# A change to a kernel

A Trainium2 kernel in Tile. Each change is traced through the code before it is run; then its result is given, and at the end why.

## The inputs

From the reference program:

~~~python
kernel_name = 'mk_adaln_attn_ffn_d1_seqx_r4_3b4c06'
~~~

The reference program's inputs, by name, type and shape:

~~~text
x: float32 [32, 64, 1024]
itok_B_0_2: int32 [32]
itok_B_0_7: int32 [32]
L0_cond_W: float32 [1024, 1024]
L0_cond_lora_A: float32 [5, 1024, 32]
L0_cond_lora_B_w: float32 [1024, 32]
L0_attn_w_qkv: float32 [1536, 1024]
L0_attn_b_qkv: float32 [1536]
L0_attn_w_o: float32 [1024, 1024]
L0_attn_b_o: float32 [1024]
L0_cond2_W: float32 [1024, 1024]
L0_cond2_Wr: float32 [8, 1024]
L0_cond2_A: float32 [8, 16, 1024]
L0_cond2_B: float32 [8, 1024, 16]
L0_ffn_W_base: float32 [1024, 1024]
L0_ffn_b_base: float32 [1024]
L0_ffn_W_router: float32 [8, 1024]
L0_ffn_A: float32 [8, 16, 1024]
L0_ffn_B: float32 [8, 1024, 16]
~~~

## The kernel

This version passes the check below.

~~~python
import math
from contextlib import ExitStack
from functools import partial
import numpy as np
import concourse.bacc as bacc
import concourse.bass as bass
import concourse.tile as tile
from concourse import mybir
from concourse._compat import with_exitstack
from concourse.bass_utils import run_bass_kernel_spmd
F32 = mybir.dt.float32
I32 = mybir.dt.int32
AF = mybir.ActivationFunctionType
ALU = mybir.AluOpType
AX = mybir.AxisListType
P = 128
D = 1024
KC = D // P
B, S = 32, 64
T = B * S
HD, NH, NKV = 32, 32, 8
E, R = 8, 16
NL, LR = 5, 32
TH = T // 2
BH = TH // S
NT = TH // P
NS = TH // 512
BS = 512 // S
WG = 256
NQ = D + 2 * NKV * HD
NF = D + E * R + E
SCALE = 1.0 / math.sqrt(HD)
_C = {}
_n = 0
for _name, _w in (
    ("ident", P),
    ("cos", S),
    ("sin", S),
    ("mask", S),
    ("parts", 2 * E),
    ("stack", P),
    ("em8", E),
    ("row", 1),
    ("biases", 10 + 2 * KC),
    ("bv", NKV * HD),
):
    _C[_name] = slice(_n, _n + _w)
    _n += _w
NCONST = _n
def constants():
    c = np.zeros((P, NCONST), np.float32)
    p = np.arange(P)
    c[:, _C["ident"]] = np.eye(P)
    inv = np.float32(1.0) / np.float32(10000.0) ** (np.arange(0, HD, 2, dtype=np.float32) / np.float32(HD))
    ang = np.arange(S, dtype=np.float32)[None, :] * inv.astype(np.float32)[(p % HD) // 2][:, None]
    c[:, _C["cos"]] = np.cos(ang)
    c[:, _C["sin"]] = np.sin(ang) * np.where(p % 2 == 0, -1.0, 1.0)[:, None]
    c[:, _C["mask"]] = np.where(np.arange(S)[None, :] <= (p % S)[:, None], 0.0, -1e20)
    c[:, _C["parts"]] = (p % 32)[:, None] == np.arange(2 * E)[None, :]
    c[:, _C["stack"]] = (p % LR)[:, None] == (p % LR)[None, :]
    c[:, _C["em8"]] = np.arange(E) - E
    c[:, _C["row"]] = p[:, None]
    return c
@with_exitstack
def block_kernel(ctx: ExitStack, tc: tile.TileContext, a, out: bass.AP):
    nc = tc.nc
    PSUM = bass.MemoryType.PSUM
    const = ctx.enter_context(tc.tile_pool(name="const", bufs=1))
    xp = ctx.enter_context(tc.tile_pool(name="xp", bufs=1))
    wp = ctx.enter_context(tc.tile_pool(name="wp", bufs=2))
    scratch = ctx.enter_context(tc.tile_pool(name="scratch", bufs=1, space=bass.MemoryType.DRAM))
    tp = ctx.enter_context(tc.tile_pool(name="tp", bufs=11))
    sm = ctx.enter_context(tc.tile_pool(name="sm", bufs=4))
    psum = ctx.enter_context(tc.tile_pool(name="psum", bufs=5, space=PSUM))
    def ps_tile(name):
        return psum.tile([P, 512], F32, tag="ps", name=name)
    def group_bank(name):
        return psum.tile([P, 512], F32, tag="bank", name=name, bufs=3)
    def tmp(name):
        return tp.tile([P, 512], F32, tag="t", name=name)
    def small(name):
        return sm.tile([P, NT, E], F32, tag="small", name=name, bufs=12)
    cst = const.tile([P, NCONST], F32, tag="consts", name="consts")
    ident, parts = cst[:, _C["ident"]], cst[:, _C["parts"]]
    stack = cst[:, _C["stack"]]
    cos, sin = cst[:, _C["cos"]], cst[:, _C["sin"]]
    mask = cst[:, _C["mask"]]
    em8, row = cst[:, _C["em8"]], cst[:, _C["row"]]
    biases, bv = cst[:, _C["biases"]], cst[:, _C["bv"]]
    index = const.tile([P, B + B // 2], I32, tag="index", name="index")
    def load_x(hf):
        t = [xp.tile([P, TH], F32, tag=f"x{kc}", name=f"x{kc}_{hf}") for kc in range(KC)]
        for kc in range(KC):
            nc.sync.dma_start(t[kc], a["xT"][kc, :, hf * TH : (hf + 1) * TH])
        return t
    in_order = ctx.enter_context(ExitStack())
    in_order.enter_context(
        tc.manual_schedule(
            engines={mybir.EngineType.SP, mybir.EngineType.PE, mybir.EngineType.DVE}
        )
    )
    bqk, bo, bb = biases[:, 0:10], biases[:, 10 : 10 + KC], biases[:, 10 + KC :]
    lab = const.tile([P, B], F32, tag="lab", name="lab")
    wrap = const.tile([P, B], F32, tag="wrap", name="wrap")
    rows_of = const.tile([P, B], I32, tag="rows_of", name="rows_of")
    lang = const.tile([P, B // 2], F32, tag="lang", name="lang")
    lbias = const.tile([P, B // 2, E], F32, tag="lbias", name="lbias")
    def labels_and_languages():
        nc.vector.tensor_copy(lab, index[:, :B])
        nc.vector.tensor_scalar(wrap, lab, 0.0, float(NL), ALU.is_lt, ALU.mult)
        nc.vector.tensor_add(lab, lab, wrap)
        nc.vector.tensor_scalar(lab, lab, 0.0, float(NL - 1), ALU.max, ALU.min)
        nc.vector.tensor_scalar(lab, lab, float(P), row, ALU.mult, ALU.add)
        nc.vector.tensor_copy(rows_of, lab)
        nc.vector.tensor_copy(lang, index[:, B:])
        nc.vector.tensor_scalar(lang, lang, float(E), None, ALU.subtract)
        nc.vector.tensor_tensor(
            lbias,
            em8.unsqueeze(1).to_broadcast([P, B // 2, E]),
            lang.unsqueeze(2).to_broadcast([P, B // 2, E]),
            ALU.is_equal,
        )
        nc.vector.tensor_scalar(lbias, lbias, 5.0, None, ALU.mult)
    H = KC // 2
    def by_sequence(m):
        return m.rearrange("p (b t) -> p b t", t=S)
    def weight_sums(w, name, s=None):
        h = w.shape[1] // 2
        a11, a12 = w[:, :h, :P], w[:, h:, :P]
        a21, a22 = w[:, :h, P:], w[:, h:, P:]
        if s is None:
            s = wp.tile([P, 4, h, P], F32, tag="s", name=f"s_{name}")
        nc.gpsimd.tensor_add(s[:, 0], a21, a22)
        nc.gpsimd.tensor_sub(s[:, 1], s[:, 0], a11)
        nc.gpsimd.tensor_sub(s[:, 2], a11, a21)
        nc.gpsimd.tensor_sub(s[:, 3], a12, s[:, 1])
        return s
    def column_sums(t, b, cols, which=range(4)):
        t1, t2, t3, t4 = (None if x is None else cols(x) for x in t)
        for j in which:
            if j == 0:
                nc.vector.tensor_sub(t1, b(0, 1), b(0, 0))
            elif j == 1:
                nc.vector.tensor_sub(t2, b(1, 1), t1)
            elif j == 2:
                nc.vector.tensor_sub(t3, b(1, 1), b(0, 1))
            else:
                nc.vector.tensor_sub(t4, b(1, 0), t2)
    class Columns:
        def __init__(self, b, n, h, tiles):
            self.b, self.n, self.h, self.tiles = b, n, h, tiles
        def make(self, kc, which=range(4)):
            whole = len(self.b(kc, 0).shape) == 2
            column_sums(
                [t and t[kc] for t in self.tiles],
                lambda i, c: self.b(i * self.h + kc, c),
                lambda t: t[:, : self.n] if whole else by_sequence(t),
                which,
            )
        def __call__(self, j, kc):
            return self.tiles[j][kc][:, : self.n]
    def columns(name, pool, b, n, h=H):
        tiles = [pool.tile([P, h, 512], F32, tag=f"sum{j}", name=f"sum{j}_{name}") for j in range(4)]
        return Columns(b, n, h, [[t[:, kc, :] for kc in range(h)] for t in tiles])
    def all_column_sums(name, pool, b, n):
        t = columns(name, pool, b, n)
        for j in range(4):
            for kc in range(H):
                t.make(kc, (j,))
        return t
    class Group:
        def __init__(self, name, w, s, t, out, extra=None, known=None, bank=group_bank, late=False):
            self.name, self.out, self.extra, self.known, self.late = name, out, extra, known, late
            self.n, self.b, self.new = t.n, t.b, bank
            h = self.h = w.shape[1] // 2
            self.weights = {"11": w[:, :h, :P], "12": w[:, h:, :P], "22": w[:, h:, P:]}
            for j in range(4):
                self.weights[f"s{j + 1}"] = s[:, j]
            self.t = t
        def right(self, x, kc):
            if x[0] == "t":
                return self.t(int(x[1]) - 1, kc)
            return self.b((int(x[0]) - 1) * self.h + kc, int(x[1]) - 1)
        def bank(self, x):
            return self.new(f"{self.name}_{x}")[:, : self.n]
        def sum(self, x):
            return tmp(f"{self.name}_{x}")[:, : self.n]
        tail = None
        def mult(self, ps, left, right, first=False):
            for kc in range(self.h):
                nc.tensor.matmul(
                    ps,
                    self.weights[left][:, kc, :],
                    self.right(right, kc),
                    start=first and kc == 0,
                    stop=kc == self.h - 1,
                    skip_group_check=True,
                )
            if self.tail is not None:
                lhs, rhs = self.tail(left, right)
                nc.tensor.matmul(ps, lhs, rhs, start=False, stop=True, skip_group_check=True)
        def more(self, ps, r, c):
            if self.extra is not None:
                for lhs, rhs in self.extra(r, c):
                    nc.tensor.matmul(ps, lhs, rhs, start=False, stop=True, skip_group_check=True)
        def tell(self, r, c, add):
            if self.known is not None:
                self.known(r, c, add)
        def p1(self):
            self.x, self.add10 = self.bank("x"), self.sum("p1")
            self.mult(self.x, "11", "11", True)
            nc.scalar.copy(self.add10, self.x)
            self.tell(1, 0, self.add10)
        def p6(self):
            self.y, self.add01 = self.bank("y"), self.sum("u1")
            self.mult(self.y, "s2", "t2", True)
            nc.vector.tensor_add(self.add01, self.y, self.add10)
            self.tell(0, 1, self.add01)
        def p5(self):
            self.z = self.bank("z")
            self.mult(self.z, "s1", "t1", True)
            if not self.late:
                self.more(self.z, 1, 1)
        def p7(self):
            self.mult(self.y, "s3", "t3")
            self.add11 = self.sum("u2")
            nc.vector.tensor_add(self.add11, self.y, self.add10)
            self.tell(1, 1, self.add11)
        def out11(self):
            self.out(1, 1, self.z, self.add11)
        def p2(self):
            self.mult(self.x, "12", "21")
            if not self.late:
                self.out00()
        def out00(self):
            self.more(self.x, 0, 0)
            self.out(0, 0, self.x, None)
        def p3(self):
            self.mult(self.z, "s4", "22")
            self.more(self.z, 0, 1)
            self.out(0, 1, self.z, self.add01)
        def p4(self):
            self.mult(self.y, "22", "t4")
            if not self.late:
                self.out10()
        def out10(self):
            self.more(self.y, 1, 0)
            self.out(1, 0, self.y, self.add10)
        MAIN = ("p1", "p6", "p5", "p7", "out11", "p2", "p3", "p4")
        EARLY = ("p1", "p2", "p6", "p5", "p7", "out11", "p4", "p3")
        def main(self):
            for step in self.MAIN:
                getattr(self, step)()
        def early(self):
            for step in self.EARLY:
                getattr(self, step)()
        def without_extra(self):
            for step in (self.p1, self.p6, self.p5, self.p7, self.p2, self.p4):
                step()
        def with_extra(self):
            self.more(self.z, 1, 1)
            self.out11()
            self.out00()
            self.p3()
            self.out10()
    class RankGroup(Group):
        def __init__(self, name, w, s, t, out, rank):
            super().__init__(name, w, s, t, out, late=True)
            self.rank = rank
        def rows(self, ps, r, c, at):
            lhs, rhs = self.rank(r, c, slice(at * LR, (at + 1) * LR))
            nc.tensor.matmul(ps, lhs, rhs, start=False, stop=True, skip_group_check=True)
        def together(self):
            for at, (ps, r, c) in enumerate(((self.x, 0, 0), (self.y, 1, 0), (self.z, 1, 1))):
                self.rows(ps, r, c, at)
            self.out11()
            self.out(0, 0, self.x, None)
        def p4(self):
            self.mult(self.y, "22", "t4")
            self.out(1, 0, self.y, self.add10)
        def p3(self):
            self.mult(self.z, "s4", "22")
            self.rows(self.z, 0, 1, 3)
            self.out(0, 1, self.z, self.add01)
        def main(self, begun=0):
            steps = (self.p1, self.p6, self.p5, self.p7, self.p2, self.together, self.p4, self.p3)
            for step in steps[begun:]:
                step()
    def load_w(from_, name):
        w = wp.tile([P, KC, WG], F32, tag="w", name=f"w_{name}")
        nc.sync.dma_start(w, from_)
        return w
    hp = ctx.enter_context(tc.tile_pool(name="hp", bufs=2))
    def gathered(hf, s, new, n):
        tiles = []
        for b0 in range(0, BS, n):
            t = new(f"a1_{hf}_{s}_{b0}")
            for b in range(n):
                at = hf * BH + s * BS + b0 + b
                nc.gpsimd.indirect_dma_start(
                    t[:, b, :],
                    None,
                    a["a1"],
                    bass.IndirectOffsetOnAxis(ap=rows_of[:, at : at + 1], axis=0),
                )
            tiles.append(t)
        return tiles
    def ranks(hf, s, x, tiles, low):
        n = BS // len(tiles)
        ps = ps_tile(f"h_{hf}_{s}")
        rows = tmp(f"rows_{hf}_{s}")
        def half(i):
            for b in range(BS):
                for g in range(4):
                    kc = i * 4 + g
                    nc.tensor.matmul(
                        ps[g * LR : (g + 1) * LR, b * S : (b + 1) * S],
                        tiles[b // n][:, b % n, kc * LR : (kc + 1) * LR],
                        x[kc][:, (s * BS + b) * S : (s * BS + b + 1) * S],
                        start=(i, b) == (0, 0),
                        stop=i == 1,
                        skip_group_check=True,
                    )
            if i == 1:
                nc.scalar.mul(rows, ps, 0.5)
        def stacked():
            ps = ps_tile(f"low_{hf}_{s}")
            nc.tensor.matmul(ps, stack, rows, start=True, stop=True)
            nc.scalar.copy(low[:, s * 512 : (s + 1) * 512], ps)
        return lambda: half(0), lambda: half(1), stacked
    def new_low(hf):
        return hp.tile([P, TH], F32, tag="hw", name=f"low_{hf}")
    later = []
    def done_later():
        while later:
            later.pop(0)()
    cqkv = scratch.tile([P, KC, NQ], F32, tag="cqkv", name="cqkv")
    cffn = scratch.tile([P, KC, NF], F32, tag="cffn", name="cffn")
    b1q = const.tile([P, NQ], F32, tag="b1q", name="b1q")
    b1d = const.tile([P, 5, P], F32, tag="b1d", name="b1d")
    b2s = scratch.tile([P, NF], F32, tag="b2s", name="b2s")
    wos = scratch.tile([P, 8, 4, 2, P], F32, tag="wos", name="wos")
    def differences(dst, src, n):
        v = src[:, : n * 2 * P].rearrange("p (g r o) -> p g r o", r=2, o=P)
        nc.gpsimd.tensor_sub(dst, v[:, :, 0, :], v[:, :, 1, :])
    with tc.tile_pool(name="gen", bufs=1) as gen:
        def low_rows(name, low, right, n, dst):
            for at in range(0, n, 512):
                m = min(512, n - at)
                ps = ps_tile(f"{name}_{at}")
                for kc in range(KC):
                    nc.tensor.matmul(
                        ps[:, :m], low[:, kc, :], right[:, kc, at : at + m],
                        start=kc == 0, stop=kc == KC - 1,
                    )
                rows = tmp(f"{name}o_{at}")
                nc.scalar.copy(rows[:, :m], ps[:, :m])
                nc.scalar.dma_start(dst[:, at : at + m], rows[:, :m])
        def rank_rows(name, low, right, n, dst):
            banks = {at: ps_tile(f"{name}_{at}") for at in range(0, n, 512)}
            def stacked(at, rows):
                ps = ps_tile(f"{name}s_{at}")
                nc.tensor.matmul(ps, stack, rows, start=True, stop=True)
                nc.scalar.copy(dst[:, at : at + 512], ps)
            def half(i):
                for at, ps in banks.items():
                    for g in range(4):
                        kc = i * H + g
                        nc.tensor.matmul(
                            ps[g * LR : (g + 1) * LR], low[:, kc, :], right[:, kc, at : at + 512],
                            start=i == 0, stop=i == 1,
                        )
                    if i == 1:
                        rows = tmp(f"{name}o_{at}")
                        nc.scalar.copy(rows, ps)
                        later.append(lambda at=at, rows=rows: stacked(at, rows))
            return lambda: half(0), lambda: half(1)
        def halves(right, n):
            return lambda kc, c: right[:, kc, c * n // 2 : (c + 1) * n // 2]
        def sums_of(name, right, n):
            t = Columns(halves(right, n), n // 2, H, [None] * 4)
            def make(*which):
                for j in which:
                    s = gen.tile([P, H, 512], F32, tag=f"sum{j}", name=f"sum{j}_{name}")
                    t.tiles[j] = [s[:, kc, :] for kc in range(H)]
                    for kc in range(H):
                        t.make(kc, (j,))
            return t, make
        def multiply(name, inner, t, n, dst, at, diagonal=False, first=(), order=None, after={}):
            h = n // 2
            ws, groups = list(first), {}
            def load(g):
                while len(ws) <= min(g, 3):
                    ws.append(load_w(a[inner][len(ws)], f"{name}{len(ws)}"))
            def out(g, r, c, ps, add):
                o = tmp(f"{name}{g}{r}{c}")[:, :h]
                if add is None:
                    nc.scalar.copy(o, ps)
                else:
                    nc.vector.tensor_add(o, ps, add)
                if diagonal and r == c:
                    d = o[:, g * P : (g + 1) * P]
                    nc.vector.tensor_add(d, d, ident)
                nc.scalar.dma_start(dst[:, g + r * H, at + c * h : at + (c + 1) * h], o)
            done = list(order) if order is not None else [(0, step) for step in Group.EARLY]
            done += [(g, step) for g in range(done[-1][0] + 1, 4) for step in Group.MAIN]
            for g, step in done:
                if g not in groups:
                    load(g + 1)
                    s = weight_sums(ws[g], f"{name}{g}")
                    groups[g] = Group(f"{name}{g}", ws[g], s, t, partial(out, g))
                getattr(groups[g], step)()
                if (g, step) in after:
                    after[g, step](ws[g])
        wq = gen.tile([P, KC, D], F32, tag="right", name="wq")
        wkv = gen.tile([P, KC, NQ - D], F32, tag="wkv", name="wkv")
        w3 = gen.tile([P, KC, D], F32, tag="right", name="w3")
        w3x = gen.tile([P, KC, NF - D], F32, tag="w3x", name="w3x")
        b1 = gen.tile([P, KC, LR], F32, tag="b1", name="b1")
        w0, w1 = (wp.tile([P, KC, WG], F32, tag="w", name=f"w_cq{g}") for g in range(2))
        first_half, second_half = slice(0, H), slice(H, KC)
        for half in (first_half, second_half):
            nc.sync.dma_start(w0[:, half], a["w1"][0, :, half])
            for kc in range(half.start, half.stop):
                nc.sync.dma_start(wq[:, kc, :], a["wqkv"][:, kc, :D])
                if kc == 0:
                    nc.sync.dma_start(b1, a["b1"])
            nc.sync.dma_start(w1[:, half], a["w1"][1, :, half])
        nc.sync.dma_start(index, a["index"])
        nc.sync.dma_start(cst, a["consts"])
        b1q_rows = rank_rows("b1q", b1, wq, D, b1q)
        t_cq = columns("cq", gen, halves(wq, D), 512)
        for which in ((0, 1), (2, 3)):
            for kc in range(H):
                t_cq.make(kc, which)
        labels_and_languages()
        t_ckv, make_ckv = sums_of("ckv", wkv, NQ - D)
        t_cf, make_cf = sums_of("cf", w3, D)
        first_pass = {}
        def gather_first(s):
            tags = iter(("w_os", "s_os"))
            first_pass[s] = gathered(
                0, s, lambda name: gen.tile([P, 4, KC * LR], F32, tag=next(tags), name=name), 4
            )
        def load_first(w):
            b1q_rows[1]()
            first_pass["x"], first_pass["low"] = load_x(0), new_low(0)
            gather_first(0)
        def first_ranks(s):
            *halves_of_ranks, stacked = ranks(0, s, first_pass["x"], first_pass[s], first_pass["low"])
            for step in halves_of_ranks:
                step()
            later.append(stacked)
            if s == 0:
                gather_first(1)
        def load_kv(w):
            nc.sync.dma_start(wkv, a["wqkv"][:, :, D:])
            done_later()
        multiply(
            "cq", "w1", t_cq, D, cqkv, 0, first=(w0, w1),
            order=[
                *((0, "p1"), (1, "p1"), (0, "p2"), (1, "p2"), (0, "p6"), (0, "p5"), (0, "p7"), (1, "p6")),
                *((0, "out11"), (0, "p4"), (0, "p3"), (1, "p5"), (1, "p7"), (1, "out11"), (1, "p4"), (1, "p3")),
            ],
            after={
                (0, "p1"): lambda w: b1q_rows[0](),
                (0, "p2"): load_first,
                (0, "p6"): lambda w: done_later(),
                (1, "p3"): load_kv,
                (2, "p7"): lambda w: first_ranks(0),
                (2, "p4"): lambda w: done_later(),
                (3, "p7"): lambda w: first_ranks(1),
                (3, "out11"): lambda w: make_ckv(0, 1, 2),
                (3, "p4"): lambda w: done_later(),
            },
        )
        b1kv_rows = rank_rows("b1kv", b1, wkv, NQ - D, b1q[:, D:])
        b1kv_rows[0]()
        make_ckv(3)
        def load_w3(w):
            nc.sync.dma_start(w3, a["w3"][:, :, :D])
            nc.sync.dma_start(w3x, a["w3"][:, :, D:])
        multiply(
            "ckv", "w1", t_ckv, NQ - D, cqkv, D,
            after={
                (0, "p1"): lambda w: b1kv_rows[1](),
                (0, "p7"): lambda w: done_later(),
                (1, "p4"): load_w3,
                (3, "out11"): lambda w: make_cf(0, 1),
            },
        )
        make_cf(2, 3)
        differences(b1d, b1q, 5)
        b2 = gen.tile([P, KC, P], F32, tag="w_os", name="b2")
        nc.sync.dma_start(b2, a["b2"])
        low_rows("b2f0", b2, w3, 512, b2s)
        def narrow(g, w):
            for r in range(2):
                ps = ps_tile(f"cx{g}{r}")
                for kc in range(KC):
                    nc.tensor.matmul(
                        ps[:, : NF - D], w[:, kc, r * P : (r + 1) * P], w3x[:, kc, :],
                        start=kc == 0, stop=kc == KC - 1,
                    )
                o = tmp(f"cx{g}{r}")[:, : NF - D]
                nc.scalar.copy(o, ps[:, : NF - D])
                nc.scalar.dma_start(cffn[:, g + r * H, D:], o)
            for n in range(2 * g, 2 * g + 2):
                wo = gen.tile([P, H, WG], F32, tag="w_os", name=f"w_os{n}")
                nc.sync.dma_start(wo, a["wo"][n % 4, :, n // 4 * H : (n // 4 + 1) * H, :])
                s = gen.tile([P, 4, 2, P], F32, tag="s_os", name=f"s_os{n}")
                weight_sums(wo, None, s)
                nc.gpsimd.dma_start(wos[:, n], s)
        multiply(
            "cf", "w2", t_cf, D, cffn, 0, diagonal=True,
            after={
                (0, "p1"): lambda w: low_rows("b2x", b2, w3x, NF - D, b2s[:, D:]),
                (0, "p7"): lambda w: low_rows("b2f1", b2, w3[:, :, 512:], 512, b2s[:, 512:]),
                (0, "p3"): lambda w: narrow(0, w),
                (1, "p4"): lambda w: narrow(1, w),
                (2, "p4"): lambda w: narrow(2, w),
                (3, "p4"): lambda w: narrow(3, w),
            },
        )
    late = {"logits": const.tile([P, KC, 32], F32, tag="wr", name="wr")}
    nc.sync.dma_start(late["logits"], a["wr2"])
    in_order.close()
    def load_late():
        nc.sync.dma_start(late["logits"][:, :, E : 2 * E], cffn[:, :, NF - E :])
    def gates_of(n, hf, lgv, more):
        nm = f"r{n}_{hf}"
        def wide(v):
            return v.unsqueeze(2).to_broadcast([P, NT, E])
        def one(name):
            return sm.tile([P, NT], F32, tag="one", name=f"{name}{nm}", bufs=10)
        em = em8.unsqueeze(1).to_broadcast([P, NT, E])
        l1 = small(f"l1{nm}")
        nc.vector.tensor_add(l1, lgv, more)
        def first_max(lv, k):
            m = one(f"m{k}")
            nc.vector.tensor_reduce(m, lv, AX.X, ALU.max)
            eq = small(f"eq{k}{nm}")
            nc.vector.tensor_tensor(eq, lv, wide(m), ALU.is_equal)
            nc.vector.tensor_mul(eq, eq, em)
            i = one(f"i{k}")
            nc.vector.tensor_reduce(i, eq, AX.X, ALU.min)
            oh = small(f"oh{k}{nm}")
            nc.vector.tensor_tensor(oh, em, wide(i), ALU.is_equal)
            return m, oh
        m1, oh1 = first_max(l1, 1)
        l2 = small(f"l2{nm}")
        nc.vector.scalar_tensor_tensor(l2, oh1, -3e38, l1, ALU.mult, ALU.add)
        m2, oh2 = first_max(l2, 2)
        e = one("e")
        nc.vector.tensor_sub(e, m2, m1)
        nc.scalar.activation(e, e, AF.Exp)
        g1 = one("g1")
        nc.vector.tensor_scalar(g1, e, 0.5, 0.5, ALU.mult, ALU.add)
        nc.vector.reciprocal(g1, g1)
        g2 = one("g2")
        nc.vector.tensor_mul(g2, g1, e)
        nc.vector.tensor_mul(oh1, oh1, wide(g1))
        nc.vector.tensor_mul(oh2, oh2, wide(g2))
        nc.vector.tensor_add(oh1, oh1, oh2)
        gates = late["pool"].tile([P, NT, E, R], F32, tag="gates", name=f"gates{nm}")
        late["gates"] = nc.gpsimd.tensor_copy(gates, oh1.unsqueeze(3).to_broadcast([P, NT, E, R]))
        return gates
    def scaled(n, hf, h, gates):
        nm = f"r{n}_{hf}"
        both = hp.tile([P, TH], F32, tag="hw", name=f"hw{nm}")
        hw = [both[:, s * 512 : (s + 1) * 512] for s in range(NS)]
        for s in range(NS):
            gp = ps_tile(f"gp{nm}_{s}")
            for i in range(4):
                nc.tensor.transpose(
                    gp[:, i * P : (i + 1) * P],
                    gates[:, s * 4 + i, :, :].rearrange("p e r -> p (e r)"),
                    ident,
                )
            gs = tmp(f"gs{nm}_{s}")
            nc.scalar.copy(gs, gp)
            nc.vector.tensor_mul(hw[s], h[s], gs)
        return hw
    def scoped(name, bufs=1, side="left"):
        return pools.enter_context(tc.tile_pool(name=name, bufs=bufs, side=side, reuse_waits="tile"))
    for hf in range(2):
        x = first_pass["x"] if hf == 0 else load_x(hf)
        def x_half(kc, c, x=x):
            return x[kc].rearrange("p (b c t) -> p b c t", c=2, t=S)[:, :, c, :]
        pools = ExitStack()
        qp = scoped(f"q{hf}")
        act = scoped(f"act{hf}")
        ep = scoped(f"e{hf}", 8)
        attention, pools = pools, ExitStack()
        xt = all_column_sums(f"x{hf}", scoped(f"sums_x{hf}"), x_half, 512)
        q = qp.tile([P, 2, BH, 4, S], F32, tag="q", name=f"q_{hf}")
        if hf == 0:
            low = first_pass["low"]
        else:
            low = new_low(hf)
            a1 = q[:, 1].rearrange("p b m t -> p b (m t)")
            with tc.issue_after(late["gates"].ins):
                tiles = [
                    gathered(hf, s, lambda name: a1[:, s * BS : (s + 1) * BS], BS) for s in range(NS)
                ]
            steps = [ranks(hf, s, x, tiles[s], low) for s in range(NS)]
            first_halves, second_halves, sums = zip(*steps)
        def low_half(c, low=low):
            return low.rearrange("p (b c t) -> p b c t", c=2, t=S)[:, :, c, :]
        k = act.tile([P, 2, BH, S], F32, tag="k", name=f"k_{hf}")
        v = act.tile([P, NT, NKV * HD], F32, tag="v", name=f"v_{hf}")
        def rope(oc, s, raw):
            bs = slice(s, BH, 2)
            dst = q[:, oc // 4, bs, oc % 4, :] if oc < KC else k[:, oc - KC, bs, :]
            c3 = cos.unsqueeze(1).to_broadcast([P, BS, S])
            s3 = sin.unsqueeze(1).to_broadcast([P, BS, S])
            t2 = tmp(f"t2_{hf}_{oc}_{s}")
            rv, t2v = by_sequence(raw), by_sequence(t2)
            nc.vector.stream_shuffle(t2, raw, [i ^ 1 for i in range(32)])
            nc.gpsimd.tensor_mul(rv, rv, c3)
            nc.vector.tensor_mul(t2v, t2v, s3)
            rotated()
            unfinished.append((dst, rv, t2v))
        unfinished = []
        def rotated():
            while unfinished:
                nc.vector.tensor_add(*unfinished.pop())
        def qk_pair(g):
            w = load_w(cqkv[:, :, g * WG : (g + 1) * WG], f"qk{hf}{g}")
            def out(r, c, ps, add):
                oc = 2 * g + r
                raw = tmp(f"raw_{hf}_{oc}_{c}")
                bias = bqk[:, oc : oc + 1]
                if add is None:
                    nc.scalar.activation(raw, ps, AF.Identity, bias=bias)
                else:
                    nc.vector.scalar_tensor_tensor(raw, ps, bias, add, ALU.add, ALU.add)
                rope(oc, c, raw)
            def rank(r, c, rows):
                b = b1d[rows, g, :] if (r, c) == (0, 1) else b1q[rows, (2 * g + r) * P : (2 * g + r + 1) * P]
                return b, low_half(c)[rows]
            return RankGroup(f"qk{hf}{g}", w, weight_sums(w, f"qk{hf}{g}"), xt, out, rank)
        begun = {}
        def v_ranks(*ts):
            for at, t in enumerate(ts):
                begun[t] = group_bank(f"v_{hf}_{t}")[:, :WG]
                rows = slice(at * LR, (at + 1) * LR)
                nc.tensor.matmul(
                    begun[t],
                    low[rows, t * P : (t + 1) * P],
                    b1q[rows, 5 * WG :],
                    start=True,
                    stop=False,
                    skip_group_check=True,
                )
        def v_mult(t):
            for kc in range(KC):
                nc.tensor.matmul(
                    begun[t],
                    x[kc][:, t * P : (t + 1) * P],
                    wv[:, kc, :],
                    start=False,
                    stop=kc == KC - 1,
                    skip_group_check=True,
                )
        def v_out(t):
            nc.vector.tensor_add(v[:, t, :], begun.pop(t), bv)
        def scores(u):
            g, b0 = u // 4, u % 4 * 4
            sc = [ps_tile(f"sc_{hf}_{u}_{j}") for j in range(4)]
            for n in range(8):
                mp, b = n // 4, b0 + n % 4
                for j in range(4):
                    rows = slice(j * HD, (j + 1) * HD)
                    nc.tensor.matmul(
                        sc[j][:, n * S : (n + 1) * S],
                        q[rows, g, b, 2 * mp : 2 * mp + 2, :].rearrange("p m t -> p (m t)"),
                        k[rows, g, b, :],
                        start=True,
                        stop=True,
                    )
            return sc
        units = {}
        def per_key(v):
            return v.rearrange("p (n t) -> p n t", t=S)
        def wide(v):
            return v.unsqueeze(2).to_broadcast([P, 8, S])
        def masked(u, sc=None):
            units[u] = []
            for j, sc in enumerate(sc or scores(u)):
                e = ep.tile([P, 512], F32, tag="e", name=f"e_{hf}_{u}_{j}")
                nc.vector.tensor_add(
                    per_key(e), per_key(sc), mask.unsqueeze(1).to_broadcast([P, 8, S])
                )
                units[u].append(e)
        def maxima(u, js=range(4)):
            for j in js:
                ev = per_key(units[u][j])
                top = sm.tile([P, 8], F32, tag="top", name=f"top_{hf}_{u}_{j}", bufs=6)
                nc.vector.tensor_reduce(top, ev, AX.X, ALU.max)
                nc.gpsimd.tensor_sub(ev, ev, wide(top))
        def normalised(u):
            for e in units[u]:
                nc.scalar.activation(e, e, AF.Exp, scale=SCALE)
            for two in range(2):
                tot = sm.tile([P, 2, 8], F32, tag="tot", name=f"tot_{hf}_{u}_{two}", bufs=4)
                es = [per_key(e) for e in units[u][2 * two : 2 * two + 2]]
                for i in range(2):
                    nc.vector.tensor_reduce(tot[:, i], es[i], AX.X, ALU.add)
                nc.vector.reciprocal(tot, tot)
                for i in range(2):
                    nc.gpsimd.tensor_mul(es[i], es[i], wide(tot[:, i]))
        def turned(u):
            turned = []
            for j, e in enumerate(units.pop(u)):
                pt = ps_tile(f"pt_{hf}_{u}_{j}")
                for n in range(4):
                    nc.tensor.transpose(pt[:, n * P : (n + 1) * P], e[:, n * P : (n + 1) * P], ident)
                ws = wsp.tile([P, 512], F32, tag="ws", name=f"ws_{hf}_{u}_{j}")
                nc.scalar.copy(ws, pt)
                turned.append(ws)
            return turned
        def values(u, turned, bank=ps_tile):
            g, b0 = u // 4, u % 4 * 4
            av = [bank(f"av_{hf}_{u}_{b}") for b in range(2)]
            for i in range(2):
                for j in range(4):
                    for b in range(2):
                        rows, head = slice(b * S, (b + 1) * S), 4 * g + j
                        nc.tensor.matmul(
                            av[b][j * HD : (j + 1) * HD, i * 256 : (i + 1) * 256],
                            v[rows, b0 // 2 + i, head * HD : (head + 1) * HD],
                            turned[j][rows].rearrange("p (m i q) -> p i m q", m=2, i=2)[:, i],
                            start=True,
                            stop=True,
                        )
            for b in range(2):
                nc.scalar.copy(
                    q[:, g, b0 + b : b0 + 4 : 2, :, :],
                    av[b].rearrange("p (i m t) -> p i m t", i=2, t=S),
                )
        pair = qk_pair(4)
        if hf == 0:
            pair.p1()
        else:
            with tc.manual_schedule(engines={mybir.EngineType.PE}):
                for do in first_halves:
                    do()
                pair.p1()
                for do in second_halves + (pair.p6,) + sums:
                    do()
        pair.main(1 + hf)
        for g in (0, 1):
            qk_pair(g).main()
        if hf == 0:
            load_late()
        def o_columns(G):
            return lambda kc, c: q[:, G, c::2, kc, :]
        def o_load(G, p):
            nm = f"o{hf}{G}{p}"
            w = wp.tile([P, 2, H, WG], F32, tag="w", name=f"w_{nm}")
            s = wp.tile([P, 2, 4, 2, P], F32, tag="s", name=f"s_{nm}")
            for i in range(2):
                nc.sync.dma_start(w[:, i], a["wo"][2 * p + i, :, G * H : (G + 1) * H, :])
                nc.sync.dma_start(s[:, i], wos[:, 4 * G + 2 * p + i])
            return w, s
        def o_sums(G, tiles, u0, u1):
            b0, b1 = 2 * (u0 % 4), 2 * (u1 - 1) % 8 + 2
            def b(i, c, kcs):
                return q[:, G, 2 * b0 + c : 2 * b1 : 2, 2 * i + kcs.start : 2 * i + kcs.stop, :]
            for kcs in [slice(0, 2)] if not isinstance(tiles[0], list) else [slice(0, 1), slice(1, 2)]:
                def cols(t):
                    if isinstance(t, list):
                        return by_sequence(t[kcs.start]).unsqueeze(2)[:, b0:b1]
                    return t.rearrange("p k (b t) -> p b k t", t=S)[:, b0:b1]
                column_sums(tiles, lambda i, c: b(i, c, kcs), cols)
        def o_pairs(G, p, ws, t, banks):
            nm = f"o{hf}{G}{p}"
            w, s = ws
            def group(i):
                g = 2 * p + i
                def known(r, c, add):
                    xo = x_half(g + r * H, c)
                    nc.gpsimd.tensor_add(xo, xo, by_sequence(add))
                def out_o(r, c, ps, add):
                    xo = x_half(g + r * H, c)
                    if G == 0:
                        bias = bo[:, g + r * H : g + r * H + 1]
                        nc.vector.scalar_tensor_tensor(xo, by_sequence(ps), bias, xo, ALU.add, ALU.add)
                    else:
                        nc.vector.tensor_add(xo, by_sequence(ps), xo)
                return Group(f"{nm}{i}", w[:, i], s[:, i], t, out_o, None, known, banks[i])
            return [group(i) for i in range(2)]
        with tc.manual_schedule():
            rotated()
            pair = qk_pair(2)
            for u in range(2):
                g = pair
                g.p1()
                g.p6()
                masked(u)
                g.p5()
                maxima(u)
                g.p7()
                g.p2()
                normalised(u)
                g.together()
                if u == 0:
                    pair = qk_pair(3)
                else:
                    wv = load_w(cqkv[:, :, 5 * WG :], f"v{hf}")
                g.p4()
                g.p3()
            v_ranks(0, 1)
            v_mult(0)
            rotated()
            pools.close()
            wsp = scoped(f"ws{hf}", 4)
            sums = scoped(f"sums_o{hf}")
            t0 = [sums.tile([P, 2, 512], F32, tag=f"sum{j}", name=f"sum{j}_o{hf}0") for j in range(4)]
            v_out(0)
            for u in range(4):
                first, second = 2 * u + 1, 2 * u + 2
                ws = turned(u)
                if u > 0:
                    normalised(u + 1)
                v_mult(first)
                v_out(first)
                if 0 < u < 3:
                    o_sums(0, t0, u - 1, u)
                masked(u + 2)
                if u == 3:
                    values(u, ws, group_bank)
                    o_sums(0, t0, u - 1, u + 1)
                    maxima(u + 2)
                    break
                v_ranks(second, second + 1)
                v_mult(second)
                maxima(u + 2)
                v_out(second)
                values(u, ws)
                if u == 0:
                    wo0 = o_load(0, 0)
            wo1 = o_load(0, 1)
            ot = Columns(o_columns(0), 512, 2, [[t[:, kc, :] for kc in range(2)] for t in t0])
            pairs = o_pairs(0, 0, wo0, ot, (group_bank, group_bank))
            pairs += o_pairs(0, 1, wo1, ot, (group_bank, group_bank))
            for u in range(4, 8):
                o = pairs[u - 4]
                ws = turned(u)
                o.p1()
                if 4 < u < 7:
                    normalised(u + 1)
                elif u == 7:
                    t1 = [
                        [ep.tile([P, 512], F32, tag="e", name=f"sumo{hf}{j}{kc}") for kc in range(2)]
                        for j in range(4)
                    ]
                    o_sums(1, t1, 4, 7)
                sc = scores(u + 2) if u < 6 else None
                o.p6()
                if u == 4:
                    normalised(u + 1)
                if u < 6:
                    masked(u + 2, sc)
                o.p5()
                o.p2()
                o.p7()
                if u < 6:
                    maxima(u + 2, range(2))
                if u == 6:
                    wo0 = o_load(1, 0)
                values(u, ws)
                o.out11()
                o.p4()
                if u < 6:
                    maxima(u + 2, range(2, 4))
                o.p3()
            o_sums(1, t1, 7, 8)
            ot = Columns(o_columns(1), 512, 2, t1)
            wo1 = o_load(1, 1)
            pairs = o_pairs(1, 0, wo0, ot, (group_bank, ps_tile))
            pools.close()
            xt = columns(f"y{hf}", scoped(f"sums_y{hf}", side="right"), x_half, 512)
            for p in range(2):
                for step in ("p1", "p6", "p5", "p7", "p2", "out11", "p4", "p3"):
                    for o in pairs:
                        getattr(o, step)()
                    if p == 1 and step in ("p5", "out11"):
                        xt.make(("p5", "out11").index(step))
                pairs = o_pairs(1, 1, wo1, ot, (group_bank, ps_tile))
            attention.close()
        late["pool"] = fp = scoped(f"ffn{hf}", side="right")
        b2f = fp.tile([P, NF], F32, tag="b2f", name=f"b2f_{hf}")
        nc.sync.dma_start(b2f, b2s)
        b3 = fp.tile([P, D], F32, tag="b3", name=f"b3_{hf}")
        nc.sync.dma_start(b3, a["b3"])
        bd = fp.tile([P, 2, P], F32, tag="bd", name=f"bd_{hf}")
        bs = fp.tile([P, 4, 3, P], F32, tag="bs", name=f"bs_{hf}")
        th = fp.tile([P, 4, 512], F32, tag="th", name=f"th_{hf}")
        for kc in range(2, H):
            xt.make(kc)
        lg = ps_tile(f"lg_{hf}")
        for c in range(2):
            rows = ps_tile(f"lgrows_{hf}_{c}")
            for kc in range(KC):
                at = kc % 4 * 32
                nc.tensor.matmul(
                    rows[at : at + 32],
                    late["logits"][:, kc, :],
                    x_half(kc, c),
                    start=(kc < 4),
                    stop=(kc >= 4),
                )
            rs = tmp(f"lgs_{hf}_{c}")
            nc.scalar.copy(rs, rows)
            for i in range(4):
                t = 4 * c + i
                nc.tensor.matmul(
                    lg[:, t * 2 * E : (t + 1) * 2 * E],
                    rs[:, i * P : (i + 1) * P],
                    parts,
                    start=True,
                    stop=True,
                )
        lgv = lg[:, : NT * 2 * E].rearrange("p (t n e) -> p t n e", n=2, e=E)
        lg3 = small(f"lg3_{hf}")
        nc.vector.tensor_copy(lg3, lgv[:, :, 1, :])
        gates2 = gates_of("2", hf, lgv[:, :, 0, :], lbias[:, hf * NT : (hf + 1) * NT, :])
        w = wp.tile([P, KC, WG], F32, tag="w", name=f"w_h{hf}")
        nc.sync.dma_start(w[:, :, :P], a["a2"])
        nc.sync.dma_start(w[:, :, P:], cffn[:, :, D : D + P])
        h = {}
        def out_h(r, c, ps, add):
            h[r, c] = tmp(f"h{hf}{r}{c}")
            if add is None:
                nc.scalar.copy(h[r, c], ps)
            else:
                nc.vector.tensor_add(h[r, c], ps, add)
        Group(f"h{hf}", w, weight_sums(w, f"h{hf}"), xt, out_h).early()
        b2v, b3v = (b[:, :D].rearrange("p (g r o) -> p g r o", r=2, o=P) for b in (b2f, b3))
        for i, b in enumerate((b2v, b3v)):
            nc.gpsimd.tensor_sub(bd[:, i], b[:, 0, 0], b[:, 0, 1])
        nc.gpsimd.tensor_add(bs[:, 0], b2v[:, 1:, 1], b3v[:, 1:, 1])
        nc.gpsimd.tensor_sub(bs[:, 1], bs[:, 0], b2v[:, 1:, 0])
        nc.gpsimd.tensor_sub(bs[:, 2], b2v[:, 1:, 0], b2v[:, 1:, 1])
        nc.gpsimd.tensor_sub(bs[:, 3], b3v[:, 1:, 0], bs[:, 1])
        def ffn_pair(g):
            w = load_w(cffn[:, :, g * WG : (g + 1) * WG], f"f{hf}{g}")
            def out_f(r, c, ps, add):
                oc = 2 * g + r
                o = tmp(f"o_{hf}_{oc}_{c}")
                if add is None:
                    nc.scalar.activation(o, ps, AF.Identity, bias=bb[:, oc : oc + 1])
                else:
                    nc.vector.scalar_tensor_tensor(o, ps, bb[:, oc : oc + 1], add, ALU.add, ALU.add)
                nc.scalar.dma_start(out[oc, :, hf, c, :], o)
            def extra(r, c):
                if (r, c) == (0, 1):
                    return [(bd[:, 0], hw2[1]), (bd[:, 1], hw3[1])]
                return [(b2v[:, 0, r], hw2[c]), (b3v[:, 0, r], hw3[c])]
            def tail(left, right):
                lhs = {"11": b2v[:, g, 0], "12": b3v[:, g, 0], "22": b3v[:, g, 1]}
                rhs = {"11": hw2[0], "21": hw3[0], "22": hw3[1]}
                return (
                    bs[:, int(left[1]) - 1, g - 1] if left[0] == "s" else lhs[left],
                    th[:, int(right[1]) - 1] if right[0] == "t" else rhs[right],
                )
            s = weight_sums(w, f"f{hf}{g}")
            if g == 0:
                return Group(f"f{hf}{g}", w, s, xt, out_f, extra, late=True)
            group = Group(f"f{hf}{g}", w, s, xt, out_f)
            group.tail = tail
            return group
        hw2 = scaled("2", hf, [h[0, c] for c in range(2)], gates2)
        ps = ps_tile(f"lgx_{hf}")
        for t in range(NT):
            nc.tensor.matmul(
                ps[:, t * E : (t + 1) * E],
                hw2[t // 4][:, t % 4 * P : (t % 4 + 1) * P],
                b2f[:, NF - E :],
                start=True,
                stop=True,
            )
        gates3 = gates_of("3", hf, ps[:, : NT * E].rearrange("p (t e) -> p t e", e=E), lg3)
        for c in range(2):
            ps = ps_tile(f"hx_{hf}_{c}")
            nc.tensor.matmul(ps, b2f[:, D : D + P], hw2[c], start=True, stop=True)
            nc.vector.tensor_add(h[1, c], h[1, c], ps)
        first = ffn_pair(0)
        first.without_extra()
        hw3 = scaled("3", hf, [h[1, c] for c in range(2)], gates3)
        first.with_extra()
        column_sums([th[:, j] for j in range(4)], lambda i, c: (hw2, hw3)[i][c], lambda t: t)
        for g in range(1, 4):
            ffn_pair(g).main()
        pools.close()
def _paired(w):
    return w.reshape(KC, P, 2, 4, P).transpose(3, 1, 0, 2, 4).reshape(4, P, KC, 2 * P)
def _chunked(w):
    return w.reshape(KC, P, -1).transpose(1, 0, 2)
def _by_member(w):
    s = w.shape[1:]
    return w.reshape(2, 4, 4, HD, *s).swapaxes(1, 2).reshape(-1, *s)
def kernel(
    x,
    itok_B_0_2,
    itok_B_0_7,
    L0_cond_W,
    L0_cond_lora_A,
    L0_cond_lora_B_w,
    L0_attn_w_qkv,
    L0_attn_b_qkv,
    L0_attn_w_o,
    L0_attn_b_o,
    L0_cond2_W,
    L0_cond2_Wr,
    L0_cond2_A,
    L0_cond2_B,
    L0_ffn_W_base,
    L0_ffn_b_base,
    L0_ffn_W_router,
    L0_ffn_A,
    L0_ffn_B,
):
    n = np.asarray
    wqkv, bqkv = n(L0_attn_w_qkv), n(L0_attn_b_qkv)
    rows = [_by_member(wqkv[:D]), wqkv[D:]]
    bias = np.concatenate([_by_member(bqkv[:D]), bqkv[D : D + 256], n(L0_attn_b_o), n(L0_ffn_b_base)])
    arrays = {
        "consts": np.concatenate(
            [constants()[:, : _C["biases"].start], bias.reshape(-1, P).T, np.tile(bqkv[D + 256 :], (P, 1))], 1
        ),
        "index": np.concatenate(
            [
                np.tile(n(itok_B_0_2), (P, 1)),
                n(itok_B_0_7).reshape(2, 4, 2, 2).transpose(2, 0, 3, 1).reshape(2, B // 2).repeat(S, 0),
            ],
            1,
        ),
        "xT": n(x).reshape(T, D).T.reshape(KC, P, T),
        "w1": _paired(n(L0_cond_W)),
        "a1": n(L0_cond_lora_A).reshape(NL, KC, P, LR).transpose(0, 2, 1, 3).reshape(NL * P, KC * LR),
        "b1": _chunked(n(L0_cond_lora_B_w)),
        "wqkv": _chunked(np.concatenate(rows).T),
        "wo": _paired(_by_member(n(L0_attn_w_o).T)),
        "w2": _paired(n(L0_cond2_W)),
        "wr2": _chunked(np.pad(n(L0_cond2_Wr).T, ((0, 0), (0, 32 - E)))),
        "a2": _chunked(n(L0_cond2_A).reshape(E * R, D).T),
        "b2": _chunked(n(L0_cond2_B).transpose(1, 0, 2).reshape(D, E * R)),
        "w3": _chunked(
            np.concatenate(
                [n(L0_ffn_W_base), n(L0_ffn_A).reshape(E * R, D), n(L0_ffn_W_router)]
            ).T
        ),
        "b3": n(L0_ffn_B).transpose(0, 2, 1).reshape(E * R, D),
    }
    arrays = {f"in_{name}": np.ascontiguousarray(v) for name, v in arrays.items()}
    nc = bacc.Bacc("TRN2", target_bir_lowering=False, num_devices=1)
    aps = {
        name[3:]: nc.dram_tensor(name, v.shape, mybir.dt.from_np(v.dtype), kind="ExternalInput").ap()
        for name, v in arrays.items()
    }
    out = nc.dram_tensor("outT", (KC, P, 2, 2, 512), F32, kind="ExternalOutput").ap()
    with tile.TileContext(nc) as tc:
        block_kernel(tc, aps, out)
    r = run_bass_kernel_spmd(nc, [arrays], core_ids=[0])
    o = n(r.results[0]["outT"]).reshape(D, 2, 2, BS, S)
    return np.ascontiguousarray(o.transpose(1, 3, 2, 4, 0)).reshape(B, S, D)
~~~

## The check

Each version is built for the chip and then run in the instruction-level simulator with its race detector on. The run must end, and the outputs must be finite and agree with the reference within bounds. A version can fail by a data race, a semaphore race, a deadlock, NaN or inf, wrong values, a read of memory that it has not written, or a refusal by the build. The simulator fills memory that was never written with NaN and refuses most reads of bytes that still belong to an earlier tile. Tile gives a tile its slot at its first write; tiles of one tag take their slots in the order in which the code first writes them, while other ready work may be reordered; a deadlock over slots is found when the kernel is built.

## Change 1, to the kernel above

~~~diff
--- before.py
+++ after.py
@@ -430,10 +430,9 @@
         nc.sync.dma_start(cst, a["consts"])
         b1q_rows = rank_rows("b1q", b1, wq, D, b1q)
         t_cq = columns("cq", gen, halves(wq, D), 512)
-        for which in ((0, 1), (2, 3)):
+        for which in ((0, 1), (2,)):
             for kc in range(H):
                 t_cq.make(kc, which)
-        labels_and_languages()
         t_ckv, make_ckv = sums_of("ckv", wkv, NQ - D)
         t_cf, make_cf = sums_of("cf", w3, D)
         first_pass = {}
@@ -445,7 +444,6 @@
         def load_first(w):
             b1q_rows[1]()
             first_pass["x"], first_pass["low"] = load_x(0), new_low(0)
-            gather_first(0)
         def first_ranks(s):
             *halves_of_ranks, stacked = ranks(0, s, first_pass["x"], first_pass[s], first_pass["low"])
             for step in halves_of_ranks:
@@ -453,6 +451,12 @@
             later.append(stacked)
             if s == 0:
                 gather_first(1)
+        def after_first_sum(w):
+            done_later()
+            for kc in range(H):
+                t_cq.make(kc, (3,))
+            labels_and_languages()
+            gather_first(0)
         def load_kv(w):
             nc.sync.dma_start(wkv, a["wqkv"][:, :, D:])
             done_later()
@@ -465,7 +469,7 @@
             after={
                 (0, "p1"): lambda w: b1q_rows[0](),
                 (0, "p2"): load_first,
-                (0, "p6"): lambda w: done_later(),
+                (0, "p6"): after_first_sum,
                 (1, "p3"): load_kv,
                 (2, "p7"): lambda w: first_ranks(0),
                 (2, "p4"): lambda w: done_later(),
~~~

### Trace

1. The diff, hunk by hunk.
 - Startup loop: `((0, 1), (2, 3))` becomes `((0, 1), (2,))`, so the four sum3 (t4) chunk writes of `t_cq` leave it. `labels_and_languages()` leaves too (lab, wrap, rows_of, lang, lbias on DVE).
 - `load_first`: loses `gather_first(0)` (gen tags `w_os`, `s_os`, eight indirect DMAs).
 - New `after_first_sum(w)`: `done_later()`, t4 for kc 0..3, labels, `gather_first(0)`.
 - The `after` table: (0,"p6") now calls it. No shape, tag or bufs changes.

2. Is t4 written before its first read? The `order` runs (0,p1), (1,p1), (0,p2), (1,p2), (0,p6), (0,p5), (0,p7), (1,p6), (0,out11), (0,p4). By operand: p1 reads "11", p2 "21", p6 "t2", p5 "t1", p7 "t3". Only p4 reads "t4", via `self.t(int(x[1]) - 1, kc)`, i.e. tiles[3]. The callback runs right after (0,p6), so all four chunks are traced before (0,p4). Group 1 reads t4 at (1,p4), and groups 2 and 3 later still. t3 is still written at startup, before (0,p7).

3. Is the t4 value the same? `nc.vector.tensor_sub(t4, b(1, 0), t2)` needs t2 and wq's second half. t2 comes from the first loop. t2's tile (tag sum1) is next rewritten by `make_ckv(0, 1, 2)` after (3,out11), and wq's tag `right` by w3/load_w3 in the ckv call. Neither comes before t4. Operands are fp32 SBUF tiles with all 128 partitions, both starting at quadrant 0. The `(3,)` tuple iterates correctly, `cols` is applied to all four tiles, and `whole` is true for 2-D wq slices.

4. Does the slot order of gen tags move? `columns` still calls `tile()` for all four sums at the same place, and sum3's first write still precedes `make_ckv(3)`, which comes after the cq call. For `w_os` and `s_os`, the first tiles are those of `gather_first(0)`, then `gather_first(1)` inside `first_ranks(0)` after (2,p7), then b2 and the wo tiles. That order is kept. `first_pass[0]` is set after (0,p6), well before (2,p7) reads it.

5. Do the gathers see valid indices? `gathered` reads `rows_of[:, at : at + 1]`. In the new callback `labels_and_languages()` precedes `gather_first(0)`, so the DVE write is recorded before the Pool DMA and Tile supplies the wait. Labels read `index` and `row` from cst, whose `dma_start` calls come before `multiply`. Leaving `gather_first(0)` in `load_first` would have read unwritten rows_of, but that line is removed. lbias is read only in `gates_of`.

6. Could in-order SP, PE and DVE form a cycle? SP: index and cst are issued before `load_w` of w2, which is traced at (1,p1) and waits for w0's slot (tag w, bufs 2), so for (0,p3). `load_x(0)` queues behind it. Does anything up to (0,p3) need x? The new callback needs wq, index and cst, all ahead on SP. The gathers need rows_of and `a["a1"]`, and no step before (2,p7) consumes them. This closes.

7. DVE order now: the add of p6 (needs y0 and add10), four t4 subtractions, labels, then the add of p7. PE order: p6, stacked matmuls, p5, p7, (1,p6), (0,p4). The p6 add waits on PE's earlier p6 and ACT's copy of p1; t4 waits on loads only; labels wait on loads only. PE p4 waits on t4, which depends on nothing at or after p4. No cycle.

8. Banks and temporaries: group banks (3) are taken x0, x1, y0, z0; z0 reuses x0's bank once (0,p2) copies it out, and p6's add of y0 stays ahead of the new DVE work. `done_later` takes the same ps tiles at the same point, before the new lines. The added lines take no `t`, `ps` or `bank` slot, so these orders stand.

9. Pool is outside the manual engines. Gathers wait on DVE labels, while the first two `weight_sums` are traced earlier and need only w0 and w1. Even if a later `weight_sums` queues behind a gather, the labels depend on none of it. DVE work in a 2-port mode may delay SWDGE descriptors, by the Trainium skill's SBUF page, but this is a stall released at the instruction's end.

10. Callback signature: `after[g, step](ws[g])` passes one argument and `after_first_sum(w)` takes one; it is defined before the call.

11. No fault was found. The riskiest access is (0,p4)'s read of t4, closed by the `t_cq.make(kc, (3,))` loop at (0,p6); next is the gather's read of rows_of, closed by labels preceding it. The forecast is a pass.

Verdict before the run: it passes the check (chance of passing: 95 in 100).

### Result

The version passed the check. It also gave the right result on a Trainium2 chip.

## Why change 1 passed

A near version read memory that it had not written, or went out of bounds:

~~~text
RuntimeError: Attempt to read data for sbuf tensor rows_of_81 (id: 10) accessed memory that's uninitialized
~~~

From that version to this one:

~~~diff
--- before.py
+++ after.py
@@ -445,5 +445,4 @@
             b1q_rows[1]()
             first_pass["x"], first_pass["low"] = load_x(0), new_low(0)
-            gather_first(0)
         def first_ranks(s):
             *halves_of_ranks, stacked = ranks(0, s, first_pass["x"], first_pass[s], first_pass["low"])
@@ -458,4 +457,5 @@
                 t_cq.make(kc, (3,))
             labels_and_languages()
+            gather_first(0)
         def load_kv(w):
             nc.sync.dma_start(wkv, a["wqkv"][:, :, D:])
~~~

The likeliest break is a read moved ahead of its write. `labels_and_languages()` used to run before `multiply`, so `rows_of` was ready when `load_first` gathered after (0, "p2"). The change puts the labels into `after_first_sum`, which runs after (0, "p6"). It is right only because `gather_first(0)` goes with them and stands below `labels_and_languages()`. The `indirect_dma_start` that reads `rows_of[:, at : at + 1]` is then traced after `nc.vector.tensor_copy(rows_of, lab)`.

The near version differs only in leaving `gather_first(0)` in `load_first`, two steps earlier in `order`. The message names `rows_of_81` as uninitialized, which fits that gather. The deciding rule comes from the code's trace order together with the message: a read traced before any write of the tile has no producer to wait for.

The other delayed value is t4. In the `cq` call its first reader is (0, "p4"), through `self.mult(self.y, "22", "t4")`. The loop `t_cq.make(kc, (3,))` runs after (0, "p6"), before that step. The first `gathered` tiles are consumed only by `first_ranks(0)` after (2, "p7").

The trace in hindsight. Step 5 decided it: labels precede the gather, and it foresaw the near version's fault. Step 2 closed t4. Step 6 has one false detail: the load of w2 waits for w0's slot, but that is not a wait "for (0,p3)". Step p3 multiplies with "s4", from the `s` tile; the last read of w0 is (0, "p4"), whose left operand is "22". In this version that load therefore also waits behind t4, but t4 needs only wq and t2, whose loads are issued earlier on SP, so the conclusion of no cycle stands. The pass settles the deadlock doubts of steps 6 to 9 for this build, and the correct chip run agrees with it.

To carry over. When a change delays the code that writes an index tile, find every traced reader, including the index operand of an indirect DMA inside a callback, and check that each now comes after the write. Do the same for each column sum moved past earlier steps.
